# A change to a kernel

A Trainium2 kernel in raw Bass. Each change is traced through the code before it is run; then its result is given, and at the end why.

## The inputs

The reference program's inputs, by name, type and shape:

~~~text
L0_attn_x: float32 [2, 2048, 512]
L0_attn_norm_scale: float32 [512]
L0_attn_in_proj_w: float32 [512, 2312]
L0_attn_conv_weight: float32 [4, 1024]
L0_attn_conv_bias: float32 [1024]
L0_attn_A_log: float32 [8]
L0_attn_dt_bias: float32 [8]
L0_attn_D: float32 [1024]
L0_attn_out_proj_w: float32 [1024, 512]
L0_ffn_router_w: float32 [64, 512]
L0_ffn_router_bias: float32 [64]
L0_ffn_gate_w: float32 [64, 128, 512]
L0_ffn_up_w: float32 [64, 128, 512]
L0_ffn_down_w: float32 [64, 512, 128]
L0_ffn_sh_gate_w: float32 [2, 512, 512]
L0_ffn_sh_up_w: float32 [2, 512, 512]
L0_ffn_sh_down_w: float32 [2, 512, 512]
~~~

## The kernel

This version passes the check below. Parts that the changes do not touch are left out, as marked.

~~~python
from contextlib import ExitStack
import concourse.bass as bass
from concourse import mybir
ALU = mybir.AluOpType
ACT = mybir.ActivationFunctionType
F32 = mybir.dt.float32
F32R = mybir.dt.float32r
BF16 = mybir.dt.bfloat16
U32 = mybir.dt.uint32
AX_X = mybir.AxisListType.X
P = 128
BATCH, SEQ, D = 2, 2048, 512
T = BATCH * SEQ
KD = D // P
E, K, F, CAP = 64, 4, 128, 64
SLOTS = E * CAP
ROW = D + 2 * K + 1
R_WEIGHT, R_SLOT, R_TOKEN = D, D + K, D + 2 * K
FS = 1024
CF = FS // P
TILES = T // P
LN_EPS, RMS_EPS = 1e-5, 1e-6
BR = 512
NR = T // BR
TR = BR // P
BS = 256
NS = T // BS
TS = BS // P
UN = CF // 2
POS = 3 * UN
XB = 3
PIECE = 2048
SHW = 2 * KD * FS + CF * D
PIECES = SHW // PIECE
PAIRS = E // 2
EU = 3
EY = 5
EW = KD * 2 * F + D
PAIR_UNIT = (NR + 1) * UN + 3
LATE = NR + 1 + XB
HALF = T + P
# ... lines 42 to 46 left out
DI, NH, DS, CONV = 1024, 8, 128, 4
HP = DI // NH
CI = DI // P
BM = 256
NM = T // BM
TM = BM // P
XM = 3
LO_AT = 32
CR = LO_AT + NH
# ... lines 56 to 65 stand in the diff
    if not is_(value, 0):
        engine.wait_ge(sem, value)
def wait_apart(c, ne, *waits):
    waits = [(sem, value if isinstance(value, int) else ne.to_reg(value)) for sem, value in waits if not is_(value, 0)]
    ne.wait_ge(c.built, c.BUILT)
    for sem, value in waits:
        ne.wait_ge(sem, value)
class Names:
# ... lines 74 to 88 stand in the diff
        self.nc, self.taken = nc, []
    def __call__(self, name):
        self.taken.append(self.nc.alloc_semaphore(name=name))
        return self.taken[-1]
    def __enter__(self):
# ... lines 94 to 98 left out
def make_constants(nc, c, pool):
# ... lines 100 to 126 left out
    g.iota(c.token_no[:], pattern=[[P, TILES]], base=1, channel_multiplier=1,
           allow_small_or_imprecise_dtypes=True).then_inc(built, 1)
    g.iota(c.slot_no[:], pattern=[[P, PAIRS]], base=0, channel_multiplier=1,
           allow_small_or_imprecise_dtypes=True).then_inc(built, 1)
    g.iota(c.spare_row[:], pattern=[[0, 1]], base=T, channel_multiplier=1,
           allow_small_or_imprecise_dtypes=True).then_inc(built, 1)
    g.tensor_copy(c.ones_bf[:], c.ones[:]).then_inc(built, 1)
# ... lines 134 to 140 stand in the diff
        order, slot_of, late = [0, 1, 2, 4, 3, 5], [0, 2, 0, 2, 0, 2], {0: [3], 1: [4], 2: [5]}
    src_r = src[0:T, :].rearrange("(b j p) d -> b p j d", p=P, j=TR)
    src_s = src[0:T, :].rearrange("(b j p) d -> b p j d", p=P, j=TS)
    acc_s = acc[0:T, :].rearrange("(b j p) d -> b p j d", p=P, j=TS)
    odd_s = acc[HALF:HALF + T, :].rearrange("(b j p) d -> b p j d", p=P, j=TS)
    xg_q = xg.rearrange("(q p) d -> q p d", p=P)
    with ExitStack() as ctx:
        def ps(name, shape, dt=F32):
            return ctx.enter_context(nc.psum_tensor(f"{name}_{tag}", shape, dt))
        f = Names()
        f.follow, f.sems = None, {}
        def sem(name):
# ... lines 153 to 168 stand in the diff
        stats = sb("stats", [P, TR, 6])
        rt = Region(nc, tag, c.first_byte + ROUTED_AT)
        r_both = rt("r_both", [P, KD, 2, E], F32R, w_at)
        rbias, zeros = rt("rbias", [P, E]), rt("zeros", [P, ROW])
        xr = rt("xr", [P, TR, D])
        hr = [rt(f"hr{u}", [P, TR, ROW]) for u in range(HR)]
        htr_hi, htr_lo = rt("htr_hi", [P, 2, BR], F32R, w_at), rt("htr_lo", [P, 2, BR], F32R, w_at)
        logit_t = rt("logit_t", [P, BR])
# ... lines 177 to 187 left out
        ex = Region(nc, tag, c.first_byte + ROUTED_AT)
        rows = [ex(f"rows{u}", [P, ROW]) for u in range(EU)]
        w = [ex(f"ew{u}", [P, 2, EW]) for u in range(EU)]
        xt = ex("xt", [P, 2, KD, P])
        esilu, eprod, pt = ex("esilu", [P, 2, F]), ex("eprod", [P, 2, F]), ex("pt", [P, 2, P])
        f.pairs_end = ex.next
        y = [ex(f"y{u}", [P, D]) for u in range(EY)]
        spare2 = ex("spare2", [P, 1])
        taken, past, hit, weight_of = ex("taken", [P, 1]), ex("past", [P, 1]), ex("hit", [P, K]), ex("weight_of", [P, 1])
        half_w, row_no = ex("half_w", [P, PAIRS]), ex("row_no", [P, PAIRS], U32)
        p_shapes = {"p_gate": [P, 2, BS], "p_up": [P, 2, BS], "p_out": [P, TS, D], "p_ts": [P, 2, BS],
                    "p_x0": [P, D], "p_x1": [P, D], "p_x2": [P, D]}
# ... lines 200 to 205 left out
        small_loaded, w_hi_done, w_lo_done, r_split = sem("small_loaded"), sem("w_hi_done"), sem("w_lo_done"), sem("r_split")
# ... lines 207 to 221 left out
        rows_sent = [sem(f"rows_sent{u}") for u in range(HR)]
        rows_loaded, w_loaded = [sem(f"rows_loaded{u}") for u in range(EU)], [sem(f"w_loaded{u}") for u in range(EU)]
        xt_full, xt_ready, gu_full, esilu_ready = sem("xt_full"), sem("xt_ready"), sem("gu_full"), sem("esilu_ready")
        weight_ready, row_no_ready, eprod_ready = sem("weight_ready"), sem("row_no_ready"), sem("eprod_ready")
        pt_full, pt_ready, y_full, y_ready = sem("pt_full"), sem("pt_ready"), sem("y_full"), sem("y_ready")
# ... lines 227 to 234 stand in the diff
                 xs[:, 1:3, :, :].rearrange("p b j d -> p (b j d)"),
                 hr[2][:, :, :].rearrange("p j d -> p (j d)")[:, 0:PIECE]]
        turned_in = lambda b, half: p_gate if b == 0 and half == 1 else p_ts
        norms = lambda at: at // TS + 1 if at < TR else at // TR + 2
        uses = lambda o: slot_of[:o + 1].count(slot_of[o])
# ... lines 240 to 271 left out
        def sync(sp):
# ... lines 273 to 277 left out
            def load_pair(q):
# ... lines 279 to 290 left out
                sp.dma_start(w[u][:], ew[q]).then_inc(w_loaded[u], 16)
            def store_turned(r, k):
                if stored(r) > 0:
                    for i, (part, ready) in enumerate(((htr_hi, htr_hi_ready), (htr_lo, htr_ready))):
                        sp.wait_ge(ready, r * KD + k + 1)
                        sp.dma_start(turned[2 * r:2 * r + 2, :, i, k * BS:(k + 1) * BS].rearrange("b p t -> p b t"),
                                     part[:, k % 2, :].bitcast(F32).rearrange("p (b t) -> p b t", b=2)).then_inc(
                                         turned_stored[k % 2], 16)
            def load_turned(b):
                for v in range(2):
                    sp.wait_ge(turned_stored[v], 32 * (KD // 2) * stored(b // 2))
                sp.wait_ge(up_full, (b - 1) * UN)
                for i, part in enumerate((hts_hi, hts_lo)):
                    sp.dma_start(part[b % 2][:, :, :].bitcast(F32).rearrange("p k t -> p (k t)"),
                                 turned[b, :, i, :]).then_inc(hts_loaded, 16)
            def load_piece(o):
                if uses(o) > 1:
                    sp.wait_ge(w_lo_done, max(e for e in range(o) if slot_of[e] == slot_of[o]) + 1)
                i = order[o]
                sp.dma_start(stage[slot_of[o]], shw[:, i * PIECE:(i + 1) * PIECE]).then_inc(piece_loaded[slot_of[o]], 16)
# ... lines 311 to 313 left out
            def load_router():
                sp.dma_start(r_raw, routw.rearrange("p (k e) -> p k e", k=KD)).then_inc(small_loaded, 16)
                sp.dma_start(rbias[:], routb.to_broadcast([P, E])).then_inc(small_loaded, 16)
# ... lines 317 to 331 left out
            def program():
                if prior:
                    load_piece(PIECES - 1)
                else:
# ... lines 336 to 343 left out
                    sp.wait_ge(w_lo_done, PIECES - 1)
# ... lines 345 to 379 left out
        def gpsimd(pool):
            g_ = nc.gpsimd
            def inv_std(r):
                for at, n in [(0, TS), (TS, TS)] if r == 0 else [(r * TR, TR)]:
                    pool.wait_ge(var_ready, norms(at))
                    g_.tensor_tensor(rstd[:, at:at + n], var_eps[:, at:at + n], c.neg_half[:, 0:n],
                                     ALU.pow).then_inc(rstd_ready, 1)
            def send_rows(r, first, count):
                if first == 0:
                    wait_apart(c, g_, (slots_cleared, 16 if clear_slots else 0), (slot_ready, r + 1))
# ... lines 390 to 395 left out
            def clear_acc(i):
                first = (NR + 1) * BS
                n = (2 * HALF - first) // (CLEARS * P)
                at = first + i * n * P
                pool.dma_start(acc[at:at + n * P, :].rearrange("(p a) d -> p a d", p=P),
                               zeros[:, 0:D].unsqueeze(1).to_broadcast([P, n, D])).then_inc(acc_cleared, 16)
# ... lines 402 to 417 left out
            def program():
# ... lines 419 to 422 left out
                if clear_slots:
                    n = SLOTS // P
                    pool.wait_ge(w_lo_done, PIECES)
                    pool.dma_start(xg.rearrange("(p a) d -> p (a d)", p=P).rearrange("p (n m) -> p n m", n=n),
                                   zeros[:, :].unsqueeze(1).to_broadcast([P, n, ROW])).then_inc(slots_cleared, 16)
                inv_std(1)
                for b in range(1, NR + 2):
                    for u in range(UN):
                        for half, full in enumerate((gate_full, up_full)):
                            n = 2 * u + half
                            if u < UN // 2 and 2 <= b:
                                pool.wait_ge(full, b * UN + u + 1)
                                send_rows(b - 2, TR * K // 2 + 2 * n, 2)
                            if u >= UN // 2 and b <= NR:
                                pool.wait_ge(full, b * UN + u + 1)
                                send_rows(b - 1, 2 * (n - UN), 2)
                        if u == UN // 2 - 1 and b + 1 < NR:
# ... lines 440 to 458 left out
                if f.follow:
                    f.follow.pool.first()
# ... lines 461 to 464 left out
                if merge_all:
                    merge((NS - 2) * BS, BS, merged_near)
# ... lines 467 to 477 left out
                if merge_all:
# ... lines 479 to 481 left out
            return part
        def scalar(act):
            a = nc.scalar
            def split(o):
                i = order[o]
# ... lines 487 to 493 stand in the diff
                    rows_of = xr
                else:
                    act.wait_ge(*loaded(b))
                act.wait_ge(mean_ready, norms(b * TS))
                act.wait_ge(rstd_ready, norms(b * TS))
                wait(act, ts_full, 2 * own(b) - 2)
                for j in range(TS):
                    at = b * TS + j
                    a.activation(hs[:, j, :], rows_of[:, j, :], ACT.Identity,
                                 bias=neg_mean[:, at:at + 1]).then_inc(hs_mid, 1)
                for j in range(TS):
                    at = b * TS + j
                    act.wait_ge(hs_mid, own(b) * TS - TS + j + 1)
                    a.activation(hs[:, j, :], hs[:, j, :], ACT.Identity,
                                 scale=rstd[:, at:at + 1]).then_inc(hs_ready, 1)
            def turned_s(b, half):
                act.wait_ge(ts_full, 2 * own(b) - 1 + half)
                a.activation(hts_hi[b % 2][:, 2 * half:2 * half + 2, :], turned_in(b, half)[:, :, :], ACT.Copy).then_inc(hts_hi_ready, 1)
# ... lines 512 to 516 left out
            def product_hi(i):
# ... lines 518 to 520 left out
                a.activation(act_hi[:, i % 2, :, :], prod[:, i % 2, :, :], ACT.Copy).then_inc(act_hi_ready, 1)
            def turned_r(r, k):
# ... lines 523 to 528 left out
                a.activation(htr_hi[:, k % 2, :], p_x0[:], ACT.Copy).then_inc(htr_hi_ready, 1)
            def turn_logits(r):
# ... lines 531 to 534 left out
                a.activation(logit_t[:], p_x1[:], ACT.Copy).then_inc(logit_t_ready, 1)
# ... lines 536 to 538 left out
            def rows_out(q):
                act.wait_ge(xt_full, q + 1)
                a.activation(xt[:, q % 2, :, :], p_x0[:, :].rearrange("p (k t) -> p k t", k=KD), ACT.Copy).then_inc(xt_ready, 1)
# ... lines 542 to 546 left out
            def expert_out(q):
# ... lines 548 to 550 left out
                a.activation(y[q % EY][:], p_x2[:], ACT.Copy).then_inc(y_ready, 1)
# ... lines 552 to 571 left out
            def program():
# ... lines 573 to 581 left out
                a.activation(r_both[:, :, 0, :], r_view, ACT.Copy).then_inc(r_split, 1)
# ... lines 583 to 617 left out
        def tensor(pe):
# ... lines 619 to 633 left out
            def gate_or_up(i, g, out, full, free):
# ... lines 635 to 640 left out
                if g == 0 and b == 0:
                    pe.wait_ge(w_lo_done, order.index(u) + 1)
# ... lines 643 to 651 left out
            def down(i):
                b, u = divmod(i, UN)
                pe.wait_ge(act_ready, i + 1)
                if b == 0 and u % 2 == 0:
                    pe.wait_ge(w_lo_done, order.index(UN + u // 2) + 1)
# ... lines 657 to 750 left out
            def program():
# ... lines 752 to 755 left out
                for b in range(NS):
                    for u in range(UN):
                        i, g = b * UN + u, b * POS + 3 * u
# ... lines 759 to 791 left out
                down(NS * UN - 1)
            part = Names()
            part.early, part.program = early, program
            return part
        def vector(dve):
            v = nc.vector
            steps = [0]
            def link(ins):
                steps[0] += 1
# ... lines 801 to 809 stand in the diff
                    norm_first(1)
                else:
                    dve.wait_ge(xr_loaded, 16 * (r + 1))
                    norm_tiles(r, range(TR))
            def norm_first(half):
                dve.wait_ge(xr_loaded if half else xr_half, 16)
                norm_tiles(0, range(half * TS, (half + 1) * TS))
            def norm_tiles(r, js):
                tiles = slice(r * TR + js[0], r * TR + js[-1] + 1)
                for j in js:
                    ins = v.bn_stats(stats[:, j, :], xr[:, j, :])
                link(ins)
                for j in js:
                    ins = v.bn_aggr(mv[:, r * TR + j, :], stats[:, j, :])
                link(ins)
                v.tensor_scalar(var_eps[:, tiles], mv[:, tiles, 1], LN_EPS, None, ALU.add).then_inc(var_ready, 1)
                v.tensor_scalar(neg_mean[:, tiles], mv[:, tiles, 0], -1.0, None, ALU.mult).then_inc(mean_ready, 1)
            def norm_apply(r):
# ... lines 828 to 830 left out
                for j in range(TR):
                    at = r * TR + j
                    v.tensor_scalar(hr[u][:, j, 0:D], xr[:, j, :], mv[:, at, 0:1], rstd[:, at:at + 1],
                                    ALU.subtract, ALU.mult).then_inc(hr_ready, 1)
                v.tensor_scalar(hr[u][:, :, R_TOKEN], c.token_no[:, r * TR:(r + 1) * TR], float(first_token), None, ALU.add)
            def turned_r(r, k):
                dve.wait_ge(htr_hi_ready, r * KD + k + 1)
                v.tensor_tensor(htr_lo[:, k % 2, :], p_x0[:], htr_hi[:, k % 2, :].bitcast(F32),
                                ALU.subtract).then_inc(htr_ready, 1)
            def choose_best(r):
# ... lines 841 to 847 left out
                v.tensor_tensor(expo[:], p_logit, top_logit[:].unsqueeze(2).to_broadcast([P, TR, E]),
                                ALU.subtract).then_inc(shifted_ready, 1)
                for j in range(TR):
                    ins = v.max(best[:, j, :], biased[:, j, :])
                link(ins)
                for j in range(TR):
                    ins = v.max_index(best_no[:, j, :], best[:, j, :], biased[:, j, :])
                link(ins)
                link(v.tensor_copy(choice[:], best_no[:, :, 0:K]))
            def mark_chosen(r):
# ... lines 858 to 862 left out
                with nc.allow_low_precision(reason="a sum of zeros and at most one 1"):
# ... lines 864 to 888 left out
            def turned_s(b, half):
                dve.wait_ge(hts_hi_ready, 2 * own(b) - 1 + half)
                v.tensor_tensor(hts_lo[b % 2][:, 2 * half:2 * half + 2, :], turned_in(b, half)[:, :, :],
                                hts_hi[b % 2][:, 2 * half:2 * half + 2, :].bitcast(F32), ALU.subtract).then_inc(hts_ready, 1)
# ... lines 893 to 896 left out
            def product_lo(i):
                dve.wait_ge(prod_ready, i + 1)
                dve.wait_ge(act_hi_ready, i + 1)
                v.tensor_tensor(act_lo[:, i % 2, :, :], prod[:, i % 2, :, :], act_hi[:, i % 2, :, :].bitcast(F32),
                                ALU.subtract).then_inc(act_ready, 1)
            def finish(b):
                dve.wait_ge(down_done, (b + 1) * UN)
# ... lines 904 to 909 left out
            def know(q):
# ... lines 911 to 917 left out
                v.scalar_tensor_tensor(row_no[:, q:q + 1], past[:], taken[:], spare2[:], ALU.mult, ALU.add).then_inc(row_no_ready, 1)
# ... lines 919 to 953 left out
            def program():
# ... lines 955 to 966 left out
                v.tensor_tensor(r_both[:, :, 1, :], r_view, r_both[:, :, 0, :].bitcast(F32), ALU.subtract).then_inc(r_split, 1)
# ... lines 968 to 1021 left out
def mamba(nc, c, s, src, dst, ins, prior):
    src_b = src[0:T, :].rearrange("(b j p) d -> b p j d", p=P, j=TM)
    odd_b = src[HALF:HALF + T, :].rearrange("(b j p) d -> b p j d", p=P, j=TM)
    dst_b = dst.rearrange("(b j p) d -> b p j d", p=P, j=TM)
    DT0, B0, C0, SSM0, GATE0 = 0, NH, NH + DS, NH + 2 * DS, NH + 2 * DS + DI
    OUTC = 1024
    IN_PIECES, OUT_PIECES = len(IN_WIDTHS), CI * D // OUTC
# ... lines 1029 to 1031 left out
    SLOT_OF = [0, 1, 2, 3, 0, 1, 2, 3, 2, 0, 1, 0, 1, 0]
    UPFRONT = IN_PIECES - 1
    SSM_PIECE, GATE_PIECE = 2, 2 + CI // 2
    HALO = CONV - 1
    CLEARED = len([name for name in prior.sems if name not in OWN])
    JOBS = 5 + 2 * CI
    J_DT, J_C, J_B, J_TOK, J_CUM = 0, 1, 2, 3, 6
    J_SSM = [4, 5, 7, 8, 9, 10, 11, 12]
    J_GATE = list(range(13, 21))
    IN_X, IN_Y = [J_GATE[2], J_GATE[3]], [None, J_GATE[4]]
    RING = [job for job in range(JOBS) if job not in IN_X + IN_Y]
    with ExitStack() as ctx:
        def ps(name, shape, dt=F32):
            return ctx.enter_context(nc.psum_tensor(f"m_{name}", shape, dt))
# ... lines 1046 to 1060 stand in the diff
        x[0], ct = sb("x0", [P, TM, D]), sb("ct", [P, BM])
        early = sb.next
        dtt = sb("dtt", [CR, BM])
        cum_t = Region(nc, "m", early)("cum_t", [NH, BM])
        tok = sb("tok", [P, TM * P + TM * NH])
        btok = tok[:, 0:TM * P].rearrange("p (j n) -> p j n", j=TM)
        dtraw = tok[:, TM * P:]
        dtv, nabs, dt, la = sb("dtv", [P, TM, NH]), sb("nabs", [P, TM, NH]), sb("dt", [P, TM, NH]), sb("la", [P, TM, NH])
        stats, mv = sb("stats", [P, TM, 6]), sb("mv", [P, TM, 2])
        var2, inv2 = sb("var2", [P, 2, TM]), sb("inv2", [P, 2, TM])
        one_inv, mean_inv = sb("one_inv", [P, TM]), sb("mean_inv", [P, TM])
        cum_rows = sb("cum_rows", [CR, BM], F32R)
        cb = sb("cb", [P, TM, P])
        cum = sb("cum", [P, 2, TM, NH])
        pick = sb("pick", [CR, NH], F32R)
        to_end, etot = sb("to_end", [P, TM, NH]), sb("etot", [P, TM, NH])
# ... lines 1077 to 1087 stand in the diff
        sb = Region(nc, "m", c.first_byte + SHARED_AT)
        both = Region(nc, "m", sb.next)
        ssm = sb("ssm", [P, CI, HALO + BM])
        stage += [both("stage2", [P, KD * 2 * P]), both("stage3", [P, KD * 2 * P])]
        sb = Region(nc, "m", c.first_byte + HS_AT)
        x[2], x[1] = sb("x2", [P, TM, D]), sb("x1", [P, TM, D])
        cdec_both = sb("cdec", [P, TM, NH, P])
        decay_both = sb("decay", [P, TM, NH, P])
        cdec, decay = [cdec_both[:, j, :, :] for j in range(TM)], [decay_both[:, j, :, :] for j in range(TM)]
        xdt_both = sb("xdt", [P, TM, NH, HP])
        xdt = [xdt_both[:, j, :, :] for j in range(TM)]
        xs, state = sb("xs", [P, NH, HP]), sb("state", [P, NH, HP])
        def wi(first, n):
            if first == DT0:
                return w_dt[:, :, 0:NH], w_dt[:, :, LO_AT:CR]
            if first < SPLIT_COL:
                return [part[:, :, first - NH:first - NH + n] for part in wi_a]
            i, at = divmod(first - SPLIT_COL, 2 * P)
            return [part[:, i, :, at:at + n] for part in wi_b]
        p_x, p_y, p_cr, p_ab = (ps(name, [P, 2, 512]) for name in ("p_x", "p_y", "p_cr", "p_ab"))
        def ab_of(job):
            for bank, jobs in ((p_x, IN_X), (p_y, IN_Y)):
                if job in jobs:
                    return bank[:, jobs.index(job), :]
            return p_ab[:, RING.index(job) % 2, :]
        heads = lambda t: t[:, :, :].rearrange("p b (h q) -> p (b h) q", q=P)
        wide = lambda t: t[:, :, :].rearrange("p b (h q) -> p (b h) q", q=BM)
# ... lines 1115 to 1117 left out
        small_loaded, w_hi_done, w_lo_done = sem("small_loaded"), sem("w_hi_done"), sem("w_lo_done")
# ... lines 1119 to 1139 left out
        def piece(i):
            at = stage[SLOT_OF[i]]
            if i < IN_PIECES:
                first, n = sum(IN_WIDTHS[:i]), IN_WIDTHS[i]
                hi, lo = wi(first, n)
                return ins["winp"][:, KD * first:KD * (first + n)], KD * n, [
                    (at[:, k * n:(k + 1) * n], hi[:, k, :], lo[:, k, :], nscale[:, k:k + 1]) for k in range(KD)]
            cols = slice((i - IN_PIECES) * OUTC, (i - IN_PIECES + 1) * OUTC)
            return ins["wout"][:, cols], OUTC, [(at[:, 0:OUTC], flat(wo_hi)[:, cols], flat(wo_lo)[:, cols], None)]
# ... lines 1149 to 1151 left out
        def sync(sp):
            def load_piece(i):
                if i == 2:
                    sp.wait_ge(prior.up_full, (NS - 1) * UN)
                if uses(i) > 1:
                    sp.wait_ge(w_lo_done, max(e for e in range(i) if SLOT_OF[e] == SLOT_OF[i]) + 1)
                w, cols, _ = piece(i)
                sp.dma_start(stage[SLOT_OF[i]][:, 0:cols], w).then_inc(piece_loaded[SLOT_OF[i]], 16)
            def early():
                sp.wait_ge(prior.y_full, PAIRS)
                for name, part in (("nscale", nscale[:]), ("convw", flat(convw)), ("convb", convb[:]),
                                   ("dskip", dskip[:])):
                    sp.dma_start(part, ins[name]).then_inc(small_loaded, 16)
                sp.dma_start(dtb[:], ins["dtb"].to_broadcast([P, NH])).then_inc(small_loaded, 16)
                sp.dma_start(a_neg[:], ins["alog"].to_broadcast([P, NH])).then_inc(small_loaded, 16)
# ... lines 1167 to 1193 left out
        def gpsimd(pool):
# ... lines 1195 to 1203 left out
            def clear_prior():
# ... lines 1205 to 1208 left out
                for name, handle in prior.sems.items():
# ... lines 1210 to 1239 left out
            def first():
# ... lines 1241 to 1253 left out
        def scalar(act):
            a = nc.scalar
            def split(i):
# ... lines 1257 to 1260 left out
                ins_.then_inc(w_hi_done, 1)
            def turned(n):
                for r in range(2):
                    act.wait_ge(t_full, n * 2 + r + 1)
                    a.activation(ht_hi[:, 2 * r:2 * r + 2, :], p_cr[:, r, :].rearrange("p (k t) -> p k t", k=2),
                                 ACT.Copy).then_inc(ht_hi_ready, 1)
            def copy_job(n, job, out, rows=P):
                act.wait_ge(ab_full, n * JOBS + job + 1)
                cols = out.free_size()
                part = ab_of(job)[0:rows, 0:cols]
                a.activation(out, part if len(out.shape) == 2 else part.rearrange("p (j q) -> p j q", j=out.shape[1]),
                             ACT.Copy).then_inc(ab_free, 1)
# ... lines 1273 to 1281 left out
            def softplus(n):
                act.wait_ge(nabs_ready, n + 1)
                a.activation(nabs[:], nabs[:], ACT.Exp).then_inc(soft_exp, 1)
                act.wait_ge(soft_exp, n + 1)
                a.activation(nabs[:], nabs[:], ACT.Ln, bias=c.ones[:, 0:1]).then_inc(soft_ready, 1)
            def block_(n):
                def ssm_job(m):
# ... lines 1289 to 1294 left out
                    a.activation(ssm[:, m, HALO:], ab_of(J_SSM[m])[:, 0:BM], ACT.Copy).then_inc(ab_free, 1)
# ... lines 1296 to 1302 left out
                a.activation(cum_t[:], ab_of(J_CUM)[0:NH, BM:2 * BM], ACT.Copy).then_inc(cum_t_ready, 1)
# ... lines 1304 to 1306 left out
                a.activation(cum_rows[0:NH, :], cum_t[:], ACT.Copy).then_inc(cum_hi_ready, 1)
                wait_apart(c, a, (ab_free, n * JOBS + J_CUM + 1), (state_dec_ready, n * TM))
                a.activation(etot[:, 0, :], cum[:, 1, 0, :], ACT.Exp, bias=c.cut[:, n:n + 1]).then_inc(etot_ready, 1)
                a.activation(etot[:, 1, :], cum[:, 1, 1, :], ACT.Exp).then_inc(etot_ready, 1)
                act.wait_ge(to_end_ready, n + 1)
                a.activation(to_end[:], to_end[:], ACT.Exp).then_inc(ends_ready, 1)
# ... lines 1313 to 1324 left out
                def silu_half(i):
                    act.wait_ge(conv_ready, n * CI + (i + 1) * CI // 2)
# ... lines 1327 to 1359 left out
                for j in range(TM):
# ... lines 1361 to 1366 left out
                    a.activation(y_hi[j][:], xt[:, :, j * P:(j + 1) * P], ACT.Copy).then_inc(y_hi_ready, 1)
# ... lines 1368 to 1371 left out
            def early(u):
                if u == 0:
                    act.wait_ge(small_loaded, 96)
                    a.activation(a_neg[:], a_neg[:], ACT.Exp).then_inc(a_exp, 1)
                    a.activation(w_dt[:, :, NH:LO_AT], c.ones[:, 0:LO_AT - NH].unsqueeze(1).to_broadcast([P, KD, LO_AT - NH]),
                                 ACT.Copy, scale=0.0).then_inc(gap_set, 1)
# ... lines 1378 to 1389 left out
                if u == 3:
# ... lines 1391 to 1395 left out
                    a.activation(pick[:], c.picks[0:CR, :], ACT.Copy).then_inc(pick_ready, 1)
            def freed(u):
                act.wait_ge(prior.up_full, (NS - 1) * UN + u + 1)
            def program():
# ... lines 1400 to 1402 left out
                act.wait_ge(prior.down_done, NS * UN)
# ... lines 1404 to 1409 left out
        def tensor(pe):
# ... lines 1411 to 1425 left out
            def ab(n, job):
# ... lines 1427 to 1430 left out
                else:
                    at = RING.index(job)
# ... lines 1433 to 1436 left out
            def project_dt(n):
                if is_(n, 0):
                    pe.wait_ge(w_lo_done, 1)
# ... lines 1440 to 1446 left out
            def project(n, job, col):
                if is_(n, 0):
                    pe.wait_ge(w_lo_done, (col - NH) // (2 * P) + 2)
# ... lines 1450 to 1455 left out
            def to_tokens(n):
                pe.wait_ge(ab_free, n * JOBS + J_B + 1)
                out = ab(n, J_TOK)
                for j in range(TM):
                    at = TM * P + j * NH
# ... lines 1461 to 1534 left out
            def out_product(n, j):
                pe.wait_ge(y_ready, n * TM + j + 1)
                if is_(n, 0):
                    pe.wait_ge(w_lo_done, N_PIECES)
# ... lines 1539 to 1596 left out
        def vector(dve):
            v = nc.vector
            steps = [0]
            def link(ins):
                steps[0] += 1
                ins.then_inc(dve_step, 1)
                dve.wait_ge(dve_step, steps[0])
            def split(i):
                dve.wait_ge(w_hi_done, i + 1)
# ... lines 1606 to 1610 left out
                ins_.then_inc(w_lo_done, 1)
# ... lines 1612 to 1628 left out
            def norm_apply(n):
# ... lines 1630 to 1632 left out
                for j in range(TM):
                    v.tensor_scalar(h[:, j, :], x[u][:, j, :], mv[:, j, 0:1], inv2[:, 1, j:j + 1],
                                    ALU.subtract, ALU.mult).then_inc(h_ready, 1)
# ... lines 1636 to 1644 left out
            def turned(n):
                for r in range(2):
                    dve.wait_ge(ht_hi_ready, n * 2 + r + 1)
                    v.tensor_tensor(ht_lo[:, 2 * r:2 * r + 2, :], p_cr[:, r, :].rearrange("p (k t) -> p k t", k=2),
                                    ht_hi[:, 2 * r:2 * r + 2, :].bitcast(F32), ALU.subtract).then_inc(ht_ready, 1)
            def time_steps(n):
# ... lines 1651 to 1653 left out
                v.scalar_tensor_tensor(nabs[:], dtv[:], -1.0, dtv[:], ALU.mult, ALU.min).then_inc(nabs_ready, 1)
# ... lines 1655 to 1660 left out
            def ends(n):
                dve.wait_ge(ab_free, n * JOBS + J_CUM + 1)
                dve.wait_ge(xs_ready, n * TM)
                v.tensor_tensor(to_end[:], cum[:, 1, :, :], cum[:, 0, :, :], ALU.subtract).then_inc(to_end_ready, 1)
            def cum_lo(n):
                dve.wait_ge(cum_hi_ready, n + 1)
                v.tensor_tensor(cum_rows[LO_AT:CR, :], cum_t[:], cum_rows[0:NH, :].bitcast(F32),
                                ALU.subtract).then_inc(cum_lo_ready, 1)
# ... lines 1669 to 1672 left out
            def differences(n, i):
                dve.wait_ge(cdec_exp, n * 2 + i + 1)
                dve.wait_ge(y_full, n * TM)
                for at in range(HH):
                    hd = i * HH + at
                    for j in range(TM):
                        v.tensor_scalar(decay[j][:, hd, :], wide(p_cr)[:, at, j * P:(j + 1) * P], cum[:, 0, j, hd:hd + 1],
                                        0.0, ALU.subtract, ALU.min).then_inc(diff_ready, 1)
# ... lines 1681 to 1695 left out
            def times_dt(n, j):
                dve.wait_ge(xtr_full, n * TM + j + 1)
                if is_(n, 0):
                    dve.wait_ge(w_lo_done, N_PIECES)
# ... lines 1700 to 1720 left out
            def halves(n, j):
                dve.wait_ge(y_hi_ready, n * TM + j + 1)
                v.tensor_tensor(y_lo[j][:], xt[:, :, j * P:(j + 1) * P], y_hi[j][:].bitcast(F32),
                                ALU.subtract).then_inc(y_ready, 1)
# ... lines 1725 to 1752 left out
            def program():
                dve.wait_ge(prior.down_done, NS * UN)
                dve.wait_ge(prior.act_hi_ready, NS * UN)
                dve.wait_ge(w_lo_done, UPFRONT)
# ... lines 1757 to 1760 left out
                for n in range(NM):
# ... lines 1762 to 1786 left out
                    if more:
                        dve.wait_ge(conv_ready, n * CI + CI)
                        v.tensor_scalar(ssm[:, :, 0:HALO], ssm[:, :, BM:BM + HALO], c.keep[:, n + 1:n + 2], None,
# ... lines 1790 to 1792 left out
                    if more:
                        turned(n + 1)
# ... lines 1795 to 1828 left out
def build(nc, ins, out):
    with ExitStack() as ctx:
        def sb(name, shape, dt=F32):
            return ctx.enter_context(nc.sbuf_tensor(name, shape, dt))
        c = Names()
        c.ones, c.ident, c.upto = sb("ones", [P, P]), sb("ident", [P, P]), sb("upto", [P, P])
        c.before, c.ones_bf = sb("before", [P, P], BF16), sb("ones_bf", [P, P], BF16)
        c.expert_no, c.neg_half = sb("expert_no", [P, E]), sb("neg_half", [P, 8])
        c.keep, c.cut = sb("keep", [P, NM + 1]), sb("cut", [P, NM])
        c.fold, c.token_no = sb("fold", [P, E]), sb("token_no", [P, TILES])
        c.slot_no, c.spare_row = sb("slot_no", [P, PAIRS]), sb("spare_row", [P, 1])
        c.picks = sb("picks", [P, NH])
        c.first_byte = (nc.sbuf_base + 31) // 32 * 32
        after_ffn = nc.dram_tensor("after_ffn", (2 * HALF, D), F32).ap()
        after_mamba = nc.dram_tensor("after_mamba", (T, D), F32).ap()
        turned = nc.dram_tensor("turned_rows", (NS, P, 2, KD * BS), F32).ap()
        xg = nc.dram_tensor("slot_rows", (SLOTS, ROW), F32).ap()
        weights = (ins["shw"], ins["routw"], ins["routb"], ins["ew"])
# ... lines 1847 to 1857 stand in the diff
                def _(sp):
                    for part in parts:
                        part.sp.program()
                @block.gpsimd
                def _(pool):
# ... lines 1863 to 1877 left out
def layouts(np, inputs):
# ... lines 1879 to 1881 left out
    gate = g["L0_ffn_sh_gate_w"].reshape(FS, D).T
    up = g["L0_ffn_sh_up_w"].reshape(FS, D).T
    gate_up = np.stack([w.reshape(KD, P, CF, P).transpose(1, 2, 0, 3) for w in (gate, up)], axis=2).reshape(P, -1)
    down = g["L0_ffn_sh_down_w"].transpose(0, 2, 1).reshape(FS, D)
# ... lines 1886 to 1889 left out
    ew = np.concatenate([gu, ed], axis=2).reshape(PAIRS, 2, P, EW).transpose(0, 2, 1, 3)
# ... lines 1891 to 1894 left out
    arrays = {
        "x": g["L0_attn_x"].reshape(T, D),
        "shw": np.concatenate([gate_up, by_slice(down, CF)], axis=1),
        "routw": by_slice(g["L0_ffn_router_w"].T, KD),
        "routb": g["L0_ffn_router_bias"].reshape(1, E),
        "ew": ew,
        "winp": in_proj,
        "wout": by_slice(g["L0_attn_out_proj_w"], CI),
        "nscale": g["L0_attn_norm_scale"].reshape(KD, P).T,
        "convw": by_slice(g["L0_attn_conv_weight"].T, CI),
        "convb": g["L0_attn_conv_bias"].reshape(CI, P).T,
        "dskip": g["L0_attn_D"].reshape(CI, P).T,
# ... lines 1907 to 1910 left out
def kernel(**inputs):
# ... lines 1912 to 1916 left out
    ins = {name[3:]: nc.dram_tensor(name, a.shape, mybir.dt.from_np(a.dtype), kind="ExternalInput").ap()
           for name, a in arrays.items()}
    out = nc.dram_tensor("out", (2 * HALF, D), F32, kind="ExternalOutput").ap()
# ... lines 1920 to 1922 left out
~~~

## The check

Each version is built for the chip and then run in the instruction-level simulator with its race detector on. The run must end, and the outputs must be finite and agree with the reference within bounds. A version can fail by a data race, a semaphore race, a deadlock, NaN or inf, wrong values, a read of memory that it has not written, or a refusal by the build. The simulator fills memory that was never written with NaN and refuses most reads of bytes that still belong to an earlier tile.

## Change 1, to the kernel above

~~~diff
--- before.py
+++ after.py
@@ -56,10 +56,10 @@
 PROJ = 2 * DI + NH + 2 * DS
 SPLIT_COL = NH + 6 * P
 IN_WIDTHS = [NH] + [2 * P] * ((PROJ - NH) // (2 * P))
-SHARED_AT = 2 * 4 * SHW
+LINE = 256
+SHARED_AT = 2 * 4 * SHW + LINE
 HS_AT = SHARED_AT + 8384
 ROUTED_AT = HS_AT + 41792
-LINE = 256
 def is_(n, value):
     return isinstance(n, int) and n == value
 def wait(engine, sem, value):
@@ -74,15 +74,24 @@
     pass
 class Region:
     def __init__(self, nc, tag, first):
-        self.nc, self.tag, self.next = nc, tag, first
-    def __call__(self, name, shape, dt=F32, like=None, past=0):
+        self.nc, self.tag, self.next, self.gaps = nc, tag, first, []
+    def pad(self, like):
+        first, self.next = self.next, self.next + (like - self.next) % LINE
+        self.gaps.append((first, self.next))
+    def __call__(self, name, shape, dt=F32, like=None):
         size = 2 if dt == BF16 else 4
         for n in shape[1:]:
             size *= n
+        size = (size + 15) // 16 * 16
         if like is not None:
-            self.next += (like + past - self.next) % LINE
-        at = self.next
-        self.next += (size + 31) // 32 * 32
+            self.pad(like)
+        fits = [gap for gap in self.gaps if gap[1] - gap[0] >= size]
+        if fits:
+            at = fits[0][0]
+            self.gaps[self.gaps.index(fits[0])] = (at + size, fits[0][1])
+        else:
+            at = self.next
+            self.next += size
         return self.nc.alloc_sbuf_tensor_at(f"{self.tag}_{name}", shape, dt, offset=at)
 class Phase:
     def __init__(self, nc):
@@ -134,7 +143,7 @@
     g.iota(c.expert_no[:], pattern=[[1, E]], base=0, channel_multiplier=0,
            allow_small_or_imprecise_dtypes=True).then_inc(built, 1)
     pool.wait_ge(built, c.BUILT)
-def ffn(nc, tag, c, sems, src, acc, xg, turned, shw, routw, routb, ew, first_token, clear_slots, merge_all, prior=None):
+def ffn(nc, tag, c, sems, src, acc, xg, turned, shw, routw, routb, ew, first_token, clear_slots, merge_all, down_past, prior=None):
     if prior is None:
         order, slot_of, late = [0, 1, 4, 2, 3, 5], [0, 1, 2, 0, 1, 2], {0: [4, 5]}
     else:
@@ -153,16 +162,18 @@
             f.sems[name] = sems(name)
             return f.sems[name]
         sb = Region(nc, tag, c.first_byte)
-        w_hi, w_lo = sb("w_hi", [P, SHW], F32R), sb("w_lo", [P, SHW], F32R)
-        w_at, gap = c.first_byte, LINE - 64
+        w_at, turned_at, down_at = c.first_byte, c.first_byte - 64, c.first_byte + down_past
+        w_hi = sb("wgu_hi", [P, 2 * KD * FS], F32R), sb("wd_hi", [P, CF * D], F32R, down_at)
+        sb.pad(w_at)
+        w_lo = sb("wgu_lo", [P, 2 * KD * FS], F32R), sb("wd_lo", [P, CF * D], F32R)
         sb = Region(nc, tag, c.first_byte + SHARED_AT)
         hts_hi, hts_lo = [None, None], [None, None]
-        hts_hi[0], hts_lo[0] = sb("hts_hi0", [P, KD, BS], F32R, w_at, gap), sb("hts_lo0", [P, KD, BS], F32R, w_at, gap)
+        hts_hi[0], hts_lo[0] = sb("hts_hi0", [P, KD, BS], F32R, turned_at), sb("hts_lo0", [P, KD, BS], F32R, turned_at)
         sb = Region(nc, tag, c.first_byte + HS_AT)
         hs = sb("hs", [P, TS, D])
         xs = sb("xs", [P, XB, TS, D])
-        hts_hi[1], hts_lo[1] = sb("hts_hi1", [P, KD, BS], F32R, w_at, gap), sb("hts_lo1", [P, KD, BS], F32R, w_at, gap)
-        act_hi, act_lo = sb("act_hi", [P, 2, 2, BS], F32R, w_at), sb("act_lo", [P, 2, 2, BS], F32R, w_at)
+        hts_hi[1], hts_lo[1] = sb("hts_hi1", [P, KD, BS], F32R, turned_at), sb("hts_lo1", [P, KD, BS], F32R, turned_at)
+        act_lo, act_hi = sb("act_lo", [P, 2, 2, BS], F32R, w_at), sb("act_hi", [P, 2, 2, BS], F32R, down_at)
         silu, prod = sb("silu", [P, 2, 2, BS]), sb("prod", [P, 2, 2, BS])
         mv = sb("mv", [P, TILES, 2])
         var_eps, rstd, neg_mean = sb("var_eps", [P, TILES]), sb("rstd", [P, TILES]), sb("neg_mean", [P, TILES])
@@ -227,8 +238,11 @@
         added, merged, merged_near, last_read = sem("added"), sem("merged"), sem("merged_near"), sem("last_read")
         LAST_READ = 32 if merge_all else 16
         dve_step = sem("dve_step")
-        wgu = lambda t: t[:, 0:2 * KD * FS].rearrange("p (n g k f) -> p n g k f", n=CF, g=2, k=KD)
-        wd = lambda t: t[:, 2 * KD * FS:SHW].rearrange("p (c d) -> p c d", c=CF)
+        wgu = lambda t: t[0][:, :].rearrange("p (n g k f) -> p n g k f", n=CF, g=2, k=KD)
+        wd = lambda t: t[1][:, :].rearrange("p (c d) -> p c d", c=CF)
+        def piece(t, i):
+            part, at = (0, i) if i < UN else (1, i - UN)
+            return t[part][:, at * PIECE:(at + 1) * PIECE]
         r_raw = picked[:, 0, :, :]
         r_view = r_raw
         stage = [hr[1][:, :, :].rearrange("p j d -> p (j d)")[:, 0:PIECE],
@@ -487,7 +501,7 @@
                 act.wait_ge(piece_loaded[slot_of[o]], 16 * uses(o))
                 if prior and o == 3:
                     act.wait_ge(prior.out_full, NM * TM)
-                a.activation(w_hi[:, i * PIECE:(i + 1) * PIECE], stage[slot_of[o]], ACT.Copy).then_inc(w_hi_done, 1)
+                a.activation(piece(w_hi, i), stage[slot_of[o]], ACT.Copy).then_inc(w_hi_done, 1)
             def normed(b):
                 rows_of = xs[:, b % XB, :, :]
                 if b == 0 and not prior:
@@ -801,9 +815,10 @@
                 ins.then_inc(dve_step, 1)
                 dve.wait_ge(dve_step, steps[0])
             def split(o):
-                cols = slice(order[o] * PIECE, (order[o] + 1) * PIECE)
+                i = order[o]
                 dve.wait_ge(w_hi_done, o + 1)
-                v.tensor_tensor(w_lo[:, cols], stage[slot_of[o]], w_hi[:, cols].bitcast(F32), ALU.subtract).then_inc(w_lo_done, 1)
+                v.tensor_tensor(piece(w_lo, i), stage[slot_of[o]], piece(w_hi, i).bitcast(F32),
+                                ALU.subtract).then_inc(w_lo_done, 1)
             def norm_stats(r):
                 if r == 0:
                     norm_first(0)
@@ -1046,15 +1061,15 @@
         def sem(name):
             return s(f"m_{name}")
         sb = Region(nc, "m", c.first_byte + ROUTED_AT)
-        w_at, gap = c.first_byte, LINE - 64
+        w_at, turned_at, out_at = c.first_byte, c.first_byte - 64, c.first_byte - 64
         wi_a = (sb("wi_a_hi", [P, KD, SPLIT_COL - NH], F32R, w_at), sb("wi_a_lo", [P, KD, SPLIT_COL - NH], F32R, w_at))
         w_dt = sb("w_dt", [P, KD, CR], F32R)
         h, bt = sb("h", [P, TM, D]), sb("bt", [P, BM])
-        ht_hi, ht_lo = sb("ht_hi", [P, KD, BM], F32R, w_at, gap), sb("ht_lo", [P, KD, BM], F32R, w_at, gap)
-        sb.next += (w_at - sb.next) % LINE
+        ht_hi, ht_lo = sb("ht_hi", [P, KD, BM], F32R, turned_at), sb("ht_lo", [P, KD, BM], F32R, turned_at)
         both, x = Region(nc, "m", sb.next), [None] * XM
         stage = [sb("stage0", [P, KD * 2 * P]), sb("stage1", [P, KD * 2 * P])]
-        y_hi, y_lo = [both("y_hi0", [P, CI, P], F32R)], [both("y_lo0", [P, CI, P], F32R)]
+        y_hi, y_lo = [both("y_hi0", [P, CI, P], F32R, out_at)], [both("y_lo0", [P, CI, P], F32R, w_at)]
+        sb.next = both.next
         nscale, convw, convb, dskip = sb("nscale", [P, KD]), sb("convw", [P, CI, CONV]), sb("convb", [P, CI]), sb("dskip", [P, CI])
         dtb, a_neg = sb("dtb", [P, NH]), sb("a_neg", [P, NH])
         assert sb.next <= prior.pairs_end
@@ -1077,11 +1092,12 @@
         state_dec = sb("state_dec", [P, NH, HP])
         sb = Region(nc, "m", c.first_byte)
         wi_b_hi = sb("wi_b_hi", [P, B_PIECES, KD, 2 * P], F32R)
-        wo_hi = sb("wo_hi", [P, CI, D], F32R)
+        wo_hi = sb("wo_hi", [P, CI, D], F32R, out_at)
         both = Region(nc, "m", sb.next)
         gate = sb("gate", [P, CI, BM])
-        y_hi.append(both("y_hi1", [P, CI, P], F32R))
-        y_lo.append(both("y_lo1", [P, CI, P], F32R))
+        y_hi.append(both("y_hi1", [P, CI, P], F32R, out_at))
+        y_lo.append(both("y_lo1", [P, CI, P], F32R, w_at))
+        sb.next = both.next
         wi_b = wi_b_hi, sb("wi_b_lo", [P, B_PIECES, KD, 2 * P], F32R)
         wo_lo = sb("wo_lo", [P, CI, D], F32R)
         xt = sb("xt", [P, CI, BM])
@@ -1847,11 +1863,11 @@
         s = lambda name: ctx.enter_context(nc.semaphore(name))
         c.built, c.BUILT = s("constants_built"), 21
         with Phase(nc) as s:
-            first = ffn(nc, "a", c, s, ins["x"], after_ffn, xg, turned, *weights, 0, True, False)
+            first = ffn(nc, "a", c, s, ins["x"], after_ffn, xg, turned, *weights, 0, True, False, 128)
             state_space = first.follow = mamba(nc, c, s, after_ffn, after_mamba, ins, first)
             own = {name: s(f"{name}_b") for name in OWN}
             second = state_space.follow = ffn(nc, "b", c, lambda name: own.get(name, first.sems[name]), after_mamba, out,
-                                              xg, turned, *weights, T, False, True, state_space)
+                                              xg, turned, *weights, T, False, True, 64, state_space)
             parts = first, state_space, second
             with nc.Block() as block:
                 @block.sync
~~~

### Trace

1. The hunks, in order.
   - Constants: `SHARED_AT` grows by `LINE` = 256, so `HS_AT` and `ROUTED_AT` move by 256.
   - `Region`: sizes round to 16 instead of 32. Padding is remembered in `gaps`, and later tensors that fit are put there.
   - `ffn` gains `down_past`: 128 for tag a, 64 for tag b.
   - `w_hi` and `w_lo` become pairs (gate/up, down). hts are aligned to -64, `act_lo` to 0, `act_hi` to `down_past`.
   - `wgu`, `wd` and `piece` index the pairs. ACT and DVE `split` use `piece`.
   - `mamba`: `wo_hi`, `y_hi` at -64, `y_lo` at 0, and `sb.next = both.next`.
   - `build` passes the two `down_past` values.

2. Base offsets relative to `c.first_byte`: `SHW` = 2·4·1024 + 8·512 = 12288, so `SHARED_AT` = 98304 + 256 = 98560. `HS_AT` = 106944 and `ROUTED_AT` = 148736. Every `like` is also relative to `c.first_byte`, so residues mod 256 do not depend on its value.

3. Do the weights fit below `SHARED_AT`?
   - Tag a: `wgu_hi` 0..32768; pad 128; `wd_hi` 32896..49280; `sb.pad(w_at)` adds 128; `wgu_lo` 49408..82176; `wd_lo` 82176..98560.
   - Tag b: pad 64; `wd_hi` 32832..49216; pad 192; `wgu_lo` again 49408.
   - Both end exactly at 98560. No gap (64 to 192 bytes) can take a 16 KiB tensor. Closed by the sum.

4. Does `piece` match the old columns? `UN` = 4 and `PIECE` = 2048. Pieces 0..3 cover 8192 columns of part 0, and 4..5 cover 4096 of part 1. `wgu` and `wd` rearrange exactly those widths. The same F32R destination is written by ACT, and the bitcast read by DVE still follows `dve.wait_ge(w_hi_done, o + 1)`. Fine.

5. Shared region: 98560 mod 256 is 0, so `hts_hi0` pads 192 to 98752 and ends at 102848; `hts_lo0` pads 0 and ends at 106944, which is `HS_AT`. It fits with nothing left.

6. HS region, common part: `hs` 106944..111040 and `xs` (12288 bytes) to 123328, which is 192 mod 256, so `hts_hi1` and `hts_lo1` take no pad and end at 131520. `act_lo` pads 64, leaving gap 131520..131584, and lies at 131584..135680. 135680 is 530·256.

7. HS region for tag a (`down_past` 128): the gap is 135680..135808. `act_hi` ends at 139904, `silu` at 144000, `prod` at 148096. `mv` (256 bytes) ends at 148352. `var_eps` (128) fits the 128-byte gap. `rstd` ends at 148480 and `neg_mean` at 148608. `stats` is 4·6·4 = 96 bytes and ends at 148704. That is under 148736, with 32 bytes spare.

8. HS region for tag b (`down_past` 64): the gap is only 135680..135744. `act_hi` 135744..139840, `silu` to 143936, `prod` to 148032, `mv` to 148288. Does `var_eps` fit a gap? The nonempty gaps are 64 and 64 bytes and it needs 128, so no. `var_eps` ends at 148416, `rstd` at 148544, `neg_mean` at 148672. `stats` (96) does not fit a 64-byte gap either, so it takes 148672..148768. `ROUTED_AT` is 148736, so `stats` crosses it by 32 bytes.
   The line `stats = sb("stats", [P, TR, 6])` directly follows the `neg_mean` line, and `rt = Region(nc, tag, c.first_byte + ROUTED_AT)` follows that, with no check between.

9. What lies at 148736? `r_both = rt("r_both", [P, KD, 2, E], F32R, w_at)`: 148736 is 581·256, so pad 0, and `r_both` starts exactly there. The shared 32 bytes are `r_both[:, 0, 0, 0:8]` (the high halves of the first eight experts' router weights) and the last eight floats of `stats`: `stats[:, 2, 4:6]` and `stats[:, 3, :]`. In the old layout `stats` ended at 148448 against `ROUTED_AT` 148480, so this overlap is new.

10. Who touches the bytes in phase b? ACT writes `r_both[:, :, 0, :]` once and increments `r_split`. DVE reads it to form the low half. The router product on PE needs `r_both` for each of the 8 row blocks. DVE runs `v.bn_stats(stats[:, j, :], xr[:, j, :])` for j = 2 and 3 of each block, then `bn_aggr` reads them.
    - Block 0: `norm_stats` waits on `xr` loads. No printed wait relates its use of `stats` to ACT's `r_both` copy.
    - Block 1: ahead of `norm_tiles`, `norm_stats` waits only `dve.wait_ge(xr_loaded, 16 * (r + 1))`, a load count. Nothing printed there waits for PE to finish reading `r_both` for block 0.
    - Block 7: the same.
    The engines run in parallel and synchronize only through semaphores, as the Trainium skill's overview says, so `stats` writes can meet PE's reads. The exact order in the DVE and PE programs is left out.

11. Could chance ordering make it harmless? No: if DVE's writes come after the split, later blocks multiply by batch statistics in place of eight router weights, and routing changes. If ACT writes between `bn_stats` and `bn_aggr`, the mean and variance of tiles 2 and 3 are spoiled. The values are finite and initialised, so NaN is not the natural form.

12. Would the build refuse it? `alloc_sbuf_tensor_at` takes offsets, and regions alias on purpose (`cum_t` over `dtt`, `both` over `stage`), so overlap alone is accepted. An assertion in the left-out lines cannot be excluded.

13. Remaining places, `mamba`. The routed region: `wi_a` to 173312, `w_dt` to 173952, `h` to 178048, `bt` to 179072, pad 64, `ht_hi` and `ht_lo` to 187328. There `y_hi0` pads 0 to 191424 and `y_lo0` lies at 191488..195584. `sb.next = both.next` covers the stages, which end at 195520. `nscale` and `convb` go into the 64-byte gap at 179072, which `ht_hi` (from 179136) does not touch. The small tensors end near 195808; `pairs_end` is 148736 + 3·2096 + 36864 + 7168 = 199056. The assert holds.

14. Weight region of `mamba`: `wi_b_hi` to 24576, pad 192, `wo_hi` 24768..41152; `gate` ends at 49344, `y_lo1` at 49408. `wi_b_lo` starts at 49408, the same as `wgu_lo`, so the per-unit waits in `freed` keep their meaning. `wo_lo` ends at 90368 and `xt` at 98560, exactly `SHARED_AT`. `ssm` takes 8288 of 8384 bytes. All close by the sums.

15. Weighing: one fault stands, the 32-byte overlap of tag b's `stats` with `r_both`. The bytes are shared by DVE statistics, ACT's split and PE's router reads, and the printed waits concern loads only. The race detector should meet the unordered pair before the final comparison; if left-out waits happen to order every pair, the simulator's refusal to read `r_both` bytes that `stats` wrote last remains, which ranks second. A left-out assertion ranks third. The forecast is a data race.

Verdict before the run: it fails with a data race (chance of passing: 6 in 100).

### Result

The version was refused by the build.

~~~text
AssertionError: SBUF tensor a_xr_71 offset=172720 not aligned to 32
  line 1936, in kernel: build(nc, ins, out)
  line 1866, in build: first = ffn(nc, "a", c, s, ins["x"], after_ffn, xg, turned, *weights, 0, True, False, 128)
  line 184, in ffn: xr = rt("xr", [P, TR, D])
  line 95, in __call__: return self.nc.alloc_sbuf_tensor_at(f"{self.tag}_{name}", shape, dt, offset=at)
~~~

## Trying a fix

The message says a_xr_71 at 172720 is not a multiple of 32. In `Region`, `(size + 15) // 16 * 16` makes `zeros` (4·521 = 2084 bytes) take 2096, so the following `xr` starts 16 off. Rounding to 32 is needed for every size, as `at` follows earlier sizes.
Two space limits follow. As step 8 found, tag b's `stats` ends 32 past `ROUTED_AT`; the 192-byte pad before `hts_hi0` can hold it, and starting `ssm` 96 later, exactly up to `HS_AT`, keeps `mamba` off those bytes.
In `mamba`, `state_dec` would end at 209952, against 209760 before the change, likely too high. Moving `dtv`, `nabs` and `dt` into the 192-byte pad before `wo_hi` restores 209760. Piece 3 of phase b overwrites that pad only after `out_full`.

~~~diff
--- before.py
+++ after.py
@@ -83,5 +83,5 @@
         for n in shape[1:]:
             size *= n
-        size = (size + 15) // 16 * 16
+        size = (size + 31) // 32 * 32
         if like is not None:
             self.pad(like)
@@ -170,4 +170,5 @@
         hts_hi, hts_lo = [None, None], [None, None]
         hts_hi[0], hts_lo[0] = sb("hts_hi0", [P, KD, BS], F32R, turned_at), sb("hts_lo0", [P, KD, BS], F32R, turned_at)
+        stats = sb("stats", [P, TR, 6])
         sb = Region(nc, tag, c.first_byte + HS_AT)
         hs = sb("hs", [P, TS, D])
@@ -178,5 +179,4 @@
         mv = sb("mv", [P, TILES, 2])
         var_eps, rstd, neg_mean = sb("var_eps", [P, TILES]), sb("rstd", [P, TILES]), sb("neg_mean", [P, TILES])
-        stats = sb("stats", [P, TR, 6])
         rt = Region(nc, tag, c.first_byte + ROUTED_AT)
         r_both = rt("r_both", [P, KD, 2, E], F32R, w_at)
@@ -1081,5 +1081,5 @@
         btok = tok[:, 0:TM * P].rearrange("p (j n) -> p j n", j=TM)
         dtraw = tok[:, TM * P:]
-        dtv, nabs, dt, la = sb("dtv", [P, TM, NH]), sb("nabs", [P, TM, NH]), sb("dt", [P, TM, NH]), sb("la", [P, TM, NH])
+        la = sb("la", [P, TM, NH])
         stats, mv = sb("stats", [P, TM, 6]), sb("mv", [P, TM, 2])
         var2, inv2 = sb("var2", [P, 2, TM]), sb("inv2", [P, 2, TM])
@@ -1094,4 +1094,5 @@
         wi_b_hi = sb("wi_b_hi", [P, B_PIECES, KD, 2 * P], F32R)
         wo_hi = sb("wo_hi", [P, CI, D], F32R, out_at)
+        dtv, nabs, dt = sb("dtv", [P, TM, NH]), sb("nabs", [P, TM, NH]), sb("dt", [P, TM, NH])
         both = Region(nc, "m", sb.next)
         gate = sb("gate", [P, CI, BM])
@@ -1102,5 +1103,5 @@
         wo_lo = sb("wo_lo", [P, CI, D], F32R)
         xt = sb("xt", [P, CI, BM])
-        sb = Region(nc, "m", c.first_byte + SHARED_AT)
+        sb = Region(nc, "m", c.first_byte + SHARED_AT + 96)
         both = Region(nc, "m", sb.next)
         ssm = sb("ssm", [P, CI, HALO + BM])
~~~

All sizes, bases and pads become multiples of 32, so the refusal goes. `stats` takes 98560..98656, `ssm` 98656..106944, and tag b's `neg_mean` ends at 148672 below `ROUTED_AT`. `state_dec` and the last expert tensor both end at 209760. The risks are left-out allocations in `rt` that may exceed the space, and left-out users of `dtv`, `nabs` or `dt` before `down_done` or after the last output product. A pass is more likely than not. Chance of passing: 68 in 100.

The patched version passed the check.

The run confirms that the 32-byte grid and the new places satisfy the check; the patched version was not run on a chip. The patch cures the refusal and keeps both `down_past` values, giving up only 16-byte packing. Rounding every size is one way to keep the grid and not, as the try says, needed: rounding each start `at` up to a multiple of 32 would keep it too. The moves of `stats`, `ssm`, `dtv`, `nabs` and `dt` were not tested alone, and the space limit behind the last three was a guess. An assertion that `sb.next` stays within `ROUTED_AT` is still missing.

## Why change 1 failed

As called here at line 95, the allocator refuses an offset that is not a multiple of 32. The rule comes from the message; the Trainium skill's SBUF page asks only that an operand start at a multiple of its element size, so it does not supply this rule. Before the change, rounding every size to 32 from a `c.first_byte` that is itself rounded to 32 kept every start on the grid.

On a chip. The build refuses this version, so no program exists and nothing reaches a chip.

The trace in hindsight. Step 1 lists the rounding from 32 to 16, but no step tested an offset that it produces against the old 32-byte grid. Step 12 is where it went wrong: "`alloc_sbuf_tensor_at` takes offsets" was taken to mean any offset.

Step 13 held more such offsets unnoticed: `convb`, placed after the 16-byte `nscale` in the gap at 179072, starts at 179088. In the expert region, with rows of 2096 bytes, `rows1` and, after 3·2096, the first `ew` buffer lie 16 off the grid. None of them was reached. Step 13 also ends its sum at the small tensors and does not carry it on to `state_dec`.

Steps 8 and 9 add up correctly: tag b's `stats` covers the first 32 bytes of `r_both`. Step 15's "one fault stands" is false, since the misaligned `xr` is a second fault; the build stopped there in tag a, so the forecast race was never put to the race detector. The patched version has no such overlap, so its pass does not show whether that race would have been reported.

To carry over. When a change alters an allocator's rounding, add up the offsets for every tensor whose byte size is not a multiple of the old grain, here 2084 bytes, and test each following start against the grid that the old rounding and base kept.
